# A change to a kernel

A Trainium2 kernel in Tile for eight cores. Each change is traced through the code before it is run; then its result is given, and at the end why.

## The inputs

From the reference program:

~~~python
kernel_name = 'mk_decoder_preln_d1_seqx_r4_e86fe8'
~~~

The reference program's inputs, by name, type and shape, before any split over the cores:

~~~text
x: bfloat16 [16, 256, 512]
fside_S2_0: bfloat16 [256]
ctx_2048: bfloat16 [16, 256, 512]
L0_attn_w_qkv: bfloat16 [1536, 512]
L0_attn_w_proj: bfloat16 [512, 512]
L0_xattn_k: bfloat16 [32, 512]
L0_ffn_gate_w: bfloat16 [512, 1536]
L0_ffn_up_w: bfloat16 [512, 1536]
L0_ffn_down_w: bfloat16 [1536, 512]
L0_ffn_gate_scale: bfloat16 [1536]
L0_ffn_up_scale: bfloat16 [1536]
L0_ffn_down_scale: bfloat16 [512]
~~~

## The kernel

This version passes the check below.

~~~python
import concourse.bass as bass
import concourse.tile as tile
from concourse import mybir
BF = mybir.dt.bfloat16
F32 = mybir.dt.float32
U16 = mybir.dt.uint16
OP = mybir.AluOpType
AF = mybir.ActivationFunctionType
AX = mybir.AxisListType
GROUP = [list(range(8))]
MAGIC = 12582912.0
SCALE = 32.0 ** -0.5
NEG = -9000000000000000.0
EPS = 1e-5
def input_shard_spec():
    cores = ("core_a", "core_b", "hbm")
    return {
        "x": (cores, None, None),
        "ctx_2048": (cores, None, None),
        "L0_ffn_gate_w": (None, cores),
        "L0_ffn_up_w": (None, cores),
        "L0_ffn_down_w": (None, cores),
        "L0_ffn_gate_scale": (cores,),
        "L0_ffn_up_scale": (cores,),
        "L0_ffn_down_scale": (cores,),
    }
def rev(ap):
    (ps, pn), (s, n) = ap.ap
    return bass.AP(tensor=ap.tensor, offset=ap.offset + s * (n - 1), ap=[[ps, pn], [-s, n]])
class Op:
    def __init__(self, eng, dur, fn, r=(), w=(), acq=(), rel=(), lat=0.0, alt=None):
        self.eng, self.dur, self.fn, self.r, self.w, self.acq, self.rel, self.lat = eng, dur, fn, r, w, acq, rel, lat
        self.alts = [(eng, dur)] + ([alt] if alt else [])
HOP = {"PE": 0.2, "ACT": 0.25, "DVE": 0.15, "POOL": 0.2, "SP": 0.0}
def schedule(ops, slots):
    writer, readers = {}, {}
    for o in ops:
        deps = set()
        for k in o.r:
            if k in writer:
                deps.add(writer[k])
        for k in o.w:
            if k in writer:
                deps.add(writer[k])
            deps.update(readers.get(k, ()))
        o.deps = [d for d in deps if d is not o]
        for k in o.r:
            readers.setdefault(k, []).append(o)
        for k in o.w:
            writer[k] = o
            readers[k] = []
        o.succ, o.prio = [], 0.0
        for d in o.deps:
            d.succ.append(o)
    for o in reversed(ops):
        o.prio = o.dur + o.lat + max((HOP[o.eng] * (c.eng != o.eng) + c.prio for c in o.succ), default=0.0)
    free = dict.fromkeys(HOP, 0.0)
    pool = {k: [0.0] * n for k, n in slots.items()}
    left = {o: len(o.deps) for o in ops}
    ready = [o for o in ops if not o.deps]
    for o in ops:
        o.at = 0.0
    order = []
    while ready:
        best = None
        for o in ready:
            t0, ok = o.at, True
            for k in set(o.acq):
                n = o.acq.count(k)
                p = sorted(pool[k])
                if len(p) < n:
                    ok = False
                    break
                t0 = max(t0, p[n - 1])
            if not ok:
                continue
            _, t, eng, dur = min((max(t0, free[e]) + d, max(t0, free[e]), e, d) for e, d in o.alts)
            if best is None or (t, -o.prio) < best[:2]:
                best = (t, -o.prio, o, eng, dur)
        assert best is not None, ("no slot left", {k: len(v) for k, v in pool.items()}, [(o.eng, o.w, o.acq) for o in ready][:12], len(order), [(o.eng, o.w) for o in order[-40:]])
        t, _, o, o.eng, o.dur = best
        ready.remove(o)
        order.append(o)
        o.start = t
        end = t + o.dur
        free[o.eng] = end
        for k in o.acq:
            p = pool[k]
            p.remove(min(p))
        for k in o.rel:
            pool[k].append(end + HOP[o.eng])
        for c in o.succ:
            c.at = max(c.at, end + o.lat + HOP[o.eng])
            left[c] -= 1
            if left[c] == 0:
                ready.append(c)
    assert len(order) == len(ops)
    print("MODEL", max(o.start + o.dur for o in ops), {e: round(sum(o.dur for o in ops if o.eng == e)) for e in HOP})
    return sorted(order, key=lambda o: o.start)
def kernel(tc, ins, outs):
    nc = tc.nc
    V, S, G, PE, SP = nc.vector, nc.scalar, nc.gpsimd, nc.tensor, nc.sync
    x, ctx, skip = ins["x"], ins["ctx_2048"], ins["fside_S2_0"]
    wqkv, wproj, kf = ins["L0_attn_w_qkv"], ins["L0_attn_w_proj"], ins["L0_xattn_k"]
    gw, uw, dw = ins["L0_ffn_gate_w"], ins["L0_ffn_up_w"], ins["L0_ffn_down_w"]
    out = outs[0]
    from contextlib import ExitStack
    with ExitStack() as es:
        const = es.enter_context(tc.sbuf_pool(name="const", bufs=1))
        work = es.enter_context(tc.sbuf_pool(name="work", bufs=2))
        small = es.enter_context(tc.sbuf_pool(name="small", bufs=4))
        late = es.enter_context(tc.sbuf_pool(name="late", bufs=2))
        psum = es.enter_context(tc.tile_pool(name="psum", bufs=2, space=bass.MemoryType.PSUM))
        dram = es.enter_context(tc.tile_pool(name="dram", bufs=1, space=bass.MemoryType.DRAM))
        def ps(tag, shape, dt=F32):
            t = psum.tile([128, 512], F32, name="ps_" + tag, tag=tag, bufs=2 if tag == "x" else 6)
            n = 1
            for s in shape[1:]:
                n *= s
            a = t[:]
            if dt == BF:
                a = a.bitcast(BF)
            a = a[:, 0:n]
            if len(shape) == 3:
                a = a.rearrange("p (a b) -> p a b", a=shape[1])
            elif len(shape) == 4:
                a = a.rearrange("p (a b c) -> p a b c", a=shape[1], b=shape[2])
            return a
        ops = []
        def op(eng, dur, fn, **kw):
            ops.append(Op(eng, dur, fn, **kw))
        def copy(o, out, in_):
            if o.eng == "ACT":
                S.copy(out=out, in_=in_)
            else:
                V.tensor_copy(out, in_)
        ones = const.tile([128, 128], BF, name="ones")
        V.memset(ones[:], 1.0)
        ident = const.tile([128, 128], BF, name="ident")
        G.affine_select(out=ident[:], in_=ones[:], pattern=[[-1, 128]], compare_op=OP.is_equal, fill=0.0, base=0, channel_multiplier=1)
        mhalf = const.tile([128, 4], F32, name="mhalf")
        V.memset(mhalf[:], -0.5)
        mask = const.tile([128, 4, 128], BF, name="mask")
        sel = const.tile([128, 4, 128], BF, name="sel")
        xp = const.tile([128, 4, 512], BF, name="xp")
        cp = const.tile([128, 4, 512], BF, name="cp")
        skp = const.tile([128, 4], BF, name="skp")
        swt = const.tile([128, 2], F32, name="swt")
        isw = const.tile([128, 2], F32, name="isw")
        sswq = const.tile([128, 1], F32, name="sswq")
        wT = const.tile([128, 4, 2048], BF, name="wT")
        xqT = const.tile([128, 4, 2, 2, 128], BF, name="xqT")
        mv1 = const.tile([128, 4, 2], F32, name="mv1")
        ng1 = const.tile([128, 4], F32, name="ng1")
        am1 = const.tile([128, 4], F32, name="am1")
        rs1 = const.tile([128, 4], F32, name="rs1")
        dq1 = const.tile([128, 4], F32, name="dq1")
        mu1 = const.tile([128, 4], F32, name="mu1")
        kpad = dram.tile([32, 640], BF, name="kpad")
        xrep = dram.tile([2, 8, 2, 16, 512], BF, name="xrep")
        def transposes(dst, src, idn):
            for a in range(4):
                PE.transpose(dst[:, a, :], src[:, a * 128:(a + 1) * 128], idn)
        def big():
            TX = late.tile([128, 2, 4, 512], BF, name="TX", tag="TX", bufs=4)
            return TX[:].rearrange("p z h l -> p (z h l)")
        def wscale(pt, wi, cnt):
            tot = small.tile([128, 1], F32, name="tot")
            V.tensor_reduce(out=tot[:], in_=pt, axis=AX.X, op=OP.add)
            V.tensor_scalar(out=swt[:, wi:wi + 1], in0=tot[:], scalar1=1.0 / cnt, scalar2=1e-5, op0=OP.mult, op1=OP.max)
            V.reciprocal(isw[:, wi:wi + 1], swt[:, wi:wi + 1])
            if wi == 0:
                V.tensor_scalar(out=sswq[:], in0=swt[:, 0:1], scalar1=SCALE, scalar2=None, op0=OP.mult)
        def tround(src, wi):
            V.tensor_scalar(out=src, in0=src, scalar1=isw[:, wi:wi + 1], scalar2=192.0, op0=OP.mult, op1=OP.add)
            V.tensor_scalar(out=src, in0=src, scalar1=193.0, scalar2=191.0, op0=OP.min, op1=OP.max)
        def unshift(o, out, in_):
            if o.eng == "ACT":
                S.activation(out=out, in_=in_, func=AF.Copy, bias=-192.0)
            else:
                V.tensor_scalar(out=out, in0=in_, scalar1=-192.0, scalar2=None, op0=OP.add)
        def start_ops():
            st = {}
            def wraw(o, n=1):
                w = st["w", o // 6][:, 0:3072].rearrange("p (o c) -> p o c", c=512)
                return w[:, o % 6:o % 6 + n]
            def xn(t):
                return st["D"][:, 0:2048].rearrange("p (t b c) -> p t b c", t=2, b=2)[:, t]
            def lx(t):
                if t == 0:
                    st["D"] = big()
                for b in range(2):
                    SP.dma_start(out=xn(t)[:, b, :], in_=x[b, t * 128:t * 128 + 128, :])
            def lw(i):
                if i % 3 == 0:
                    st["w", i // 3] = big()
                SP.dma_start(out=wraw(2 * i, 2), in_=wqkv[i * 256:i * 256 + 256, :].rearrange("(o p) c -> p o c", p=128))
            def absw(i):
                st["abs", i] = st["D"][:, 2048 + 1024 * (i % 2):3072 + 1024 * (i % 2)].rearrange("p (o c) -> p o c", o=2)
                V.tensor_scalar(out=st["abs", i].bitcast(U16), in0=wraw(2 * i, 2).bitcast(U16), scalar1=0x7FFF, scalar2=None, op0=OP.bitwise_and)
            def sums(i):
                if i == 0:
                    st["pt"] = ps("x", [128, 512])
                for o in range(2):
                    PE.matmul(st["pt"], lhsT=ones[:], rhs=st["abs", i][:, o, :], start=(i == 0 and o == 0), stop=(i == 5 and o == 1))
            def tr(o):
                st["t", o] = ps("g", [128, 4, 128], BF)
                transposes(st["t", o], wraw(o)[:, 0, :], ident[:])
            def stats(t, b):
                q = 2 * t + b
                bs = small.tile([128, 6], F32, name="st")
                V.bn_stats(bs[:], xn(t)[:, b, :])
                V.bn_aggr(mv1[:, q, :], bs[:])
                V.tensor_scalar(out=ng1[:, q:q + 1], in0=mv1[:, q, 0:1], scalar1=-1.0, scalar2=None, op0=OP.mult)
                if b == 1:
                    V.tensor_scalar(out=rs1[:, q - 1:q + 1], in0=mv1[:, q - 1:q + 1, 1], scalar1=EPS, scalar2=None, op0=OP.add)
            def xc(q, n=1):
                return st["C"].bitcast(F32)[:, q * 512:(q + n) * 512].rearrange("p (q c) -> p q c", q=n)
            def cen(t, b):
                q = 2 * t + b
                if q == 0:
                    st["C"] = big()
                S.activation(out=xc(q)[:, 0], in_=xn(t)[:, b, :], func=AF.Identity, bias=ng1[:, q:q + 1])
            def pw(t):
                c = slice(2 * t, 2 * t + 2)
                G.tensor_tensor(out=rs1[:, c], in0=rs1[:, c], in1=mhalf[:, c], op=OP.pow)
            def am(t):
                c = slice(2 * t, 2 * t + 2)
                V.tensor_reduce(out=am1[:, c], in_=xc(2 * t, 2), axis=AX.X, op=OP.max, apply_absolute_value=True)
                V.tensor_mul(dq1[:, c], am1[:, c], rs1[:, c])
                V.tensor_scalar(out=dq1[:, c], in0=dq1[:, c], scalar1=1e-5, scalar2=1.0 / 127.0, op0=OP.max, op1=OP.mult)
                V.reciprocal(mu1[:, c], dq1[:, c])
                V.tensor_mul(mu1[:, c], mu1[:, c], rs1[:, c])
            def rnd(q):
                S.activation(out=xc(q)[:, 0], in_=xc(q)[:, 0], func=AF.Copy, scale=mu1[:, q:q + 1], bias=MAGIC)
            def deq(q):
                st["xq", q] = work.tile([128, 512], BF, name="xq")
                V.tensor_scalar(out=st["xq", q][:], in0=xc(q)[:, 0], scalar1=MAGIC, scalar2=dq1[:, q:q + 1], op0=OP.subtract, op1=OP.mult)
            def xtr(q):
                st["xt", q] = ps("g", [128, 4, 128], BF)
                transposes(st["xt", q], st["xq", q][:], ident[:])
            op("SP", 0.9, lambda: lx(0), w=[("xn", 0)], acq=["TX"], lat=2.0)
            for i in range(6):
                op("SP", 0.8, lambda i=i: lw(i), w=[("wraw", i), "dmaw"], acq=["TX"] if i % 3 == 0 else [], lat=2.0)
                if i == 2:
                    op("ACT", 1.3, lambda: None, w=["warm"])
            op("SP", 0.8, lambda: lx(1), r=["dmaw"], w=[("xn", 1), "dmaw"], lat=0.0)
            for t in range(2):
                for b in range(2):
                    q = 2 * t + b
                    op("DVE", 0.75, lambda t=t, b=b: stats(t, b), r=[("xn", t)] + ([("mv", q - 1)] if b else []), w=[("mv", q)])
                    op("ACT", 0.61, lambda t=t, b=b: cen(t, b), r=[("mv", q), "warm"], w=[("xc", q)], acq=["TX"] if q == 0 else [])
                op("POOL", 0.66, lambda t=t: pw(t), r=[("mv", 2 * t + 1)], w=[("rs1", t)])
                op("DVE", 1.45, lambda t=t: am(t), r=[("rs1", t), ("xc", 2 * t), ("xc", 2 * t + 1)] + (["wabs5"] if t else []), w=[("mu", t)], rel=["TX"] if t else [])
                for b in range(2):
                    q = 2 * t + b
                    op("ACT", 0.61, lambda q=q: rnd(q), r=[("mu", t)], w=[("xr", q)])
                    op("DVE", 0.4, lambda q=q: deq(q), r=[("xr", q)] + ([("xq", 2)] if q == 3 else []), w=[("xq", q)], acq=["xq"], rel=["TX"] if q == 3 else [])
                    op("PE", 0.35, lambda q=q: xtr(q), r=[("xq", q), "ident"], w=[("xqp", q)], acq=["g"], rel=["xq"])
                    ev = Op("ACT", 0.48, None, r=[("xqp", q)], w=[("xqT", t, b)], rel=["g"], alt=("DVE", 0.33))
                    ev.fn = lambda ev=ev, q=q, t=t, b=b: copy(ev, xqT[:, :, t, b, :], st["xt", q])
                    ops.append(ev)
            for i in range(6):
                op("DVE", 0.34, lambda i=i: absw(i), r=[("wraw", i), ("xn", 0)], w=[("abs", i)], acq=["wabs"])
                op("PE", 0.7, lambda i=i: sums(i), r=[("abs", i)], w=["pt"] + (["wabs5"] if i == 5 else []), acq=["x"] if i == 0 else [], rel=["wabs"])
            op("DVE", 1.1, lambda: wscale(st["pt"], 0, 1536 * 512.0), r=["pt"], w=["isw0"], rel=["x"])
            for i in (0, 2, 1, 3, 4, 5):
                op("DVE", 0.7, lambda i=i: tround(wraw(2 * i, 2), 0), r=["isw0", ("abs", i)], w=[("tern", i)])
            for o in (0, 1, 4, 5, 2, 3, 6, 7, 8, 9, 10, 11):
                op("PE", 0.3, lambda o=o: tr(o), r=[("tern", o // 2), "ident"], w=[("wtp", o), ("trs", o // 6)], acq=["g"], rel=["TX"] if o in (3, 11) else [])
                ev = Op("ACT", 0.48, None, r=[("wtp", o)], w=[("wT", o)], rel=["g"], alt=("DVE", 0.33))
                ev.fn = lambda ev=ev, o=o: unshift(ev, wT[:, :, o * 128:(o + 1) * 128], st["t", o])
                ops.append(ev)
        permI = const.tile([128, 128], BF, name="permI")
        zsel = const.tile([128, 2, 2, 16], BF, name="zsel")
        bsk = const.tile([128, 4, 8, 8, 2], BF, name="bsk")
        x2T = const.tile([128, 4, 4, 128], BF, name="x2T")
        red = const.tile([128, 16], BF, name="red")
        red2 = const.tile([128, 8, 2], BF, name="red2")
        skf = const.tile([128, 4], F32, name="skf")
        qT = const.tile([128, 4, 2, 2, 128], BF, name="qT")
        kT = const.tile([128, 4, 2, 2, 128], BF, name="kT")
        va = const.tile([128, 2, 2, 16, 33], BF, name="va")
        res = const.tile([128, 4, 512], F32, name="res")
        fwg = const.tile([128, 8, 1536], BF, name="fwg")
        fwd = const.tile([128, 8, 768], BF, name="fwd")
        aTs = [const.tile([128, 4, 2, 64, 2], BF, name="aT%d" % t) for t in range(2)]
        vTs = [const.tile([128, 2, 4, 128], BF, name="vT%d" % t) for t in range(2)]
        uss = [const.tile([128, 2, 512], BF, name="us%d" % t) for t in range(2)]
        G.memset(va[:, :, :, :, 32:33], 1.0)
        gut = fwg[:].rearrange("p r (m q) -> p (r m) q", m=16)
        dwt = fwd[:].rearrange("p r (c n) -> p c r n", c=12)
        def qkv_ops(t):
            def qk(which, dst, sc, c2):
                st = {}
                def mm():
                    st["p"] = ps("g", [128, 2, 256])
                    for ci in range(2):
                        o = which * 512 + (c2 + ci) * 128
                        for kc in range(4):
                            PE.matmul(st["p"][:, ci, :], lhsT=wT[:, kc, o:o + 128], rhs=xqT[:, kc, t].rearrange("p b n -> p (b n)"), start=(kc == 0), stop=(kc == 3))
                def ev():
                    S.activation(out=dst[:, c2:c2 + 2, t].rearrange("p c b n -> p c (b n)"), in_=st["p"], func=AF.Copy, scale=sc)
                key = (which, t, c2)
                op("PE", 1.02, mm, r=[("xqT", t, 0), ("xqT", t, 1), ("wT", which * 4 + c2), ("wT", which * 4 + c2 + 1)], w=[(key, "p")], acq=["g"])
                op("ACT", 0.57, ev, r=[(key, "p")], w=[("qk", which, t, c2), ("qk", which, t, c2 + 1)], rel=["g"])
            def vv(b):
                st = {}
                def mm():
                    st["p"] = ps("g", [128, 16, 32])
                    for kc in range(4):
                        PE.matmul(st["p"].rearrange("p h d -> p (h d)"), lhsT=xqT[:, kc, t, b, :], rhs=wT[:, kc, 1024:1536], start=(kc == 0), stop=(kc == 3))
                op("PE", 1.02, mm, r=[("xqT", t, b)] + [("wT", o) for o in range(8, 12)], w=[("vp", t, b)], acq=["g"])
                o = Op("DVE", 0.66, None, r=[("vp", t, b)], w=[("va", t, b)], rel=["g"], alt=("ACT", 0.57))
                def ev():
                    if o.eng == "ACT":
                        S.activation(out=va[:, t, b, :, 0:32], in_=st["p"], func=AF.Copy, scale=swt[:, 0:1])
                    else:
                        V.tensor_scalar(out=va[:, t, b, :, 0:32], in0=st["p"], scalar1=swt[:, 0:1], scalar2=None, op0=OP.mult)
                o.fn = ev
                ops.append(o)
            for c2 in (0, 2):
                qk(0, qT, sswq[:], c2)
                qk(1, kT, swt[:, 0:1], c2)
            vv(0)
            vv(1)
        def ln_ops(key, src, src_key, tag):
            st = {}
            def stats():
                bs = small.tile([128, 6], F32, name="st")
                st["mv"] = small.tile([128, 2], F32, name="mv")
                V.bn_stats(bs[:], src)
                V.bn_aggr(st["mv"][:], bs[:])
                st["rs"] = small.tile([128, 1], F32, name="rs")
                V.tensor_scalar(out=st["rs"][:], in0=st["mv"][:, 1:2], scalar1=EPS, scalar2=None, op0=OP.add)
            def rsq():
                G.tensor_tensor(out=st["rs"][:], in0=st["rs"][:], in1=mhalf[:, 0:1], op=OP.pow)
            def nbias():
                st["nb"] = small.tile([128, 1], F32, name="nb")
                V.tensor_scalar(out=st["nb"][:], in0=st["mv"][:, 0:1], scalar1=-1.0, scalar2=st["rs"][:], op0=OP.mult, op1=OP.mult)
            def apply():
                st["y"] = work.tile([128, 512], BF, name="ln_" + tag)
                S.activation(out=st["y"][:], in_=src, func=AF.Identity, bias=st["nb"][:], scale=st["rs"][:])
            op("DVE", 0.75, stats, r=[src_key], w=[(key, "mv")])
            op("POOL", 0.5, rsq, r=[(key, "mv")], w=[(key, "rs")])
            op("DVE", 0.13, nbias, r=[(key, "rs")], w=[(key, "nb")])
            op("ACT", 0.7, apply, r=[(key, "nb"), src_key], w=[(key, "y")], acq=["ln" + tag])
            return st
        def attn_ops(t, aT):
            nu = t + 1
            nchunk = 4 // nu
            def unit(b, u):
                st = {}
                K = ("unit", t, b, u)
                qkr = [("qk", w, tt, u * nchunk + c) for c in range(nchunk) for w, tt in [(0, t)] + [(1, x) for x in range(nu)]]
                def nm0():
                    st["nm"] = work.tile([128, 128], BF, name="nm")
                    G.memset(st["nm"][:], 0.0)
                op("POOL", 0.14, nm0, w=[(K, "nm0")], acq=["nm"])
                def scores(gp):
                    sps = [ps("g", [128, nchunk, nu, 128]) for _ in range(2)]
                    for sp in sps:
                        PE.matmul(sp[:, :, t, :], lhsT=ident[:], rhs=mask[:, 0:nchunk, :], start=True, stop=False, skip_group_check=True)
                    for ci in range(nchunk):
                        for gi, sp in enumerate(sps):
                            gs = slice(64 * gp + 32 * gi, 64 * gp + 32 * gi + 32)
                            PE.matmul(sp[:, ci], lhsT=qT[gs, u * nchunk + ci, t, b, :], rhs=kT[gs, u * nchunk + ci, 0:nu, b, :], start=False, stop=(ci == nchunk - 1), skip_group_check=True)
                    st["s", gp] = sps
                def rmax(gp, gi):
                    g = 2 * gp + gi
                    V.tensor_reduce(out=st["nm"][:, 32 * g + u * nchunk:32 * g + (u + 1) * nchunk], in_=st["s", gp][gi].rearrange("p c k m -> p c (k m)"), axis=AX.X, op=OP.max, negate=True)
                def nmt():
                    st["nmp"] = ps("g", [128, 128], BF)
                    PE.transpose(st["nmp"], st["nm"][:], ident[:])
                def nmc():
                    st["nmT"] = work.tile([128, 128], BF, name="nmT")
                    V.tensor_copy(st["nmT"][:], st["nmp"])
                def probs(gp):
                    if gp == 0:
                        st["pT"] = work.tile([128, 4, nchunk, nu, 128], BF, name="pT")
                    sps = [ps("g", [128, nchunk, nu, 128]) for _ in range(2)]
                    for ci in range(nchunk):
                        c = u * nchunk + ci
                        for mb in range(nu):
                            for gi, sp in enumerate(sps):
                                gs = slice(64 * gp + 32 * gi, 64 * gp + 32 * gi + 32)
                                PE.matmul(sp[:, ci, mb], lhsT=kT[gs, c, mb, b, :], rhs=qT[gs, c, t, b, :], start=True, stop=False, skip_group_check=True)
                            for gi, sp in enumerate(sps):
                                gs = slice(64 * gp + 32 * gi, 64 * gp + 32 * gi + 32)
                                PE.matmul(sp[:, ci, mb], lhsT=sel[gs, c, :], rhs=st["nmT"][gs, :], start=False, stop=True, skip_group_check=True)
                    st["e", gp] = sps
                def ex(gp, gi):
                    S.activation(out=st["pT"][:, 2 * gp + gi], in_=st["e", gp][gi], func=AF.Exp)
                def causal(g):
                    G.affine_select(out=st["pT"][:, g, :, t, :], in_=st["pT"][:, g, :, t, :], pattern=[[0, nchunk], [1, 128]], compare_op=OP.is_ge, fill=0.0, base=0, channel_multiplier=-1)
                def pv(half):
                    h0 = (u * nchunk + half * 2) * 4
                    p = ps("g", [128, 8, 33])
                    for hi in range(8):
                        c, g = (h0 + hi) // 4, (h0 + hi) % 4
                        for mb in range(nu):
                            PE.matmul(p[:, hi, :], lhsT=st["pT"][:, g, c - u * nchunk, mb, :], rhs=va[:, mb, b, h0 + hi, :], start=(mb == 0), stop=(mb == nu - 1))
                    st["pv", half] = p
                def norm(half):
                    h0 = (u * nchunk + half * 2) * 4
                    if u == 0 and half == 0:
                        avs[b] = work.tile([128, 16, 32], F32, name="av")
                    p = st["pv", half]
                    rc = small.tile([128, 8, 1], F32, name="rc")
                    V.reciprocal(rc[:], p[:, :, 32:33])
                    V.tensor_tensor(out=avs[b][:, h0:h0 + 8, :], in0=p[:, :, 0:32], in1=rc[:].to_broadcast([128, 8, 32]), op=OP.mult)
                for gp in range(2):
                    op("PE", 0.77 if t == 0 else 0.51, lambda gp=gp: scores(gp), r=qkr + [(K, "nm0"), "mask"], w=[(K, "s", gp)], acq=["g", "g"])
                    for gi in range(2):
                        op("DVE", 0.6, lambda gp=gp, gi=gi: rmax(gp, gi), r=[(K, "s", gp), (K, "nm0")], w=[(K, "nm", gp, gi)], rel=["g"])
                op("PE", 0.12, nmt, r=[(K, "nm", gp, gi) for gp in range(2) for gi in range(2)], w=[(K, "nmp")], acq=["g"], rel=["nm"])
                op("DVE", 0.13, nmc, r=[(K, "nmp")], w=[(K, "nmT")], acq=["nmT"], rel=["g"])
                for gp in range(2):
                    op("PE", 0.6, lambda gp=gp: probs(gp), r=qkr + [(K, "nmT"), "sel"] + ([(K, "e", 0)] if gp else []), w=[(K, "e", gp)], acq=["g", "g"] + ([] if gp else ["pT"]), rel=["nmT"] if gp else [])
                    for gi in range(2):
                        op("ACT", 0.48, lambda gp=gp, gi=gi: ex(gp, gi), r=[(K, "e", gp)], w=[(K, "p", gp, gi), "table"], rel=["g"])
                        op("POOL", 0.5 if t == 0 else 0.35, lambda g=2 * gp + gi: causal(g), r=[(K, "p", gp, gi)], w=[(K, "pc", gp, gi)])
                for half in range(nchunk // 2):
                    last = half == nchunk // 2 - 1
                    op("PE", 0.5 if t == 0 else 0.9, lambda half=half: pv(half), r=[(K, "pc", gp, gi) for gp in range(2) for gi in range(2)] + [("va", x, b) for x in range(nu)], w=[(K, "pv", half)], acq=["g"], rel=["pT"] if last else [])
                    op("DVE", 0.5, lambda half=half: norm(half), r=[(K, "pv", half)], w=[("av", t, b, u * nchunk // 2 + half)], acq=["av"] if u == 0 and half == 0 else [], rel=["g"])
            avs = {}
            def fin(b):
                st = {}
                def quant():
                    avf = avs[b][:].rearrange("p h d -> p (h d)")
                    dq = small.tile([128, 1], F32, name="dq")
                    V.tensor_reduce(out=dq[:], in_=avf, axis=AX.X, op=OP.max, apply_absolute_value=True)
                    V.tensor_scalar(out=dq[:], in0=dq[:], scalar1=1e-5, scalar2=1.0 / 127.0, op0=OP.max, op1=OP.mult)
                    mu = small.tile([128, 1], F32, name="mu")
                    V.reciprocal(mu[:], dq[:])
                    V.tensor_scalar(out=avf, in0=avf, scalar1=mu[:], scalar2=MAGIC, op0=OP.mult, op1=OP.add)
                    st["aq"] = work.tile([128, 512], BF, name="aq")
                    V.tensor_scalar(out=st["aq"][:], in0=avf, scalar1=MAGIC, scalar2=dq[:], op0=OP.subtract, op1=OP.mult)
                def tr():
                    st["p"] = ps("g", [128, 4, 128], BF)
                    transposes(st["p"], st["aq"][:], ident[:])
                K = ("fin", t, b)
                op("DVE", 1.6, quant, r=[("av", t, b, i) for i in range(2)], w=[(K, "aq")], acq=["aq"], rel=["av"])
                op("PE", 0.3, tr, r=[(K, "aq")], w=[(K, "p")], acq=["g"], rel=["aq"])
                o = Op("ACT", 0.48, None, r=[(K, "p")], w=[("aT", t, b)], rel=["g"], alt=("DVE", 0.4))
                o.fn = lambda: copy(o, aT[:, :, :, :, b], st["p"].rearrange("p k (h n) -> p k h n", h=2))
                ops.append(o)
            for b in range(2):
                for u in range(nu):
                    unit(b, u)
                fin(b)
        def proj_ops(t, aT, vT, us, hh):
            st = {}
            q = t * 2 + hh
            K = ("proj", q)
            def mm():
                st["p"] = ps("g", [128, 512])
                for kc in range(4):
                    PE.matmul(st["p"], lhsT=aT[:, kc, hh].rearrange("p n b -> p (n b)"), rhs=wT[:, kc, 1536:2048], start=(kc == 0), stop=(kc == 3))
            def add():
                V.scalar_tensor_tensor(out=res[:, q, :], in0=st["p"], scalar=swt[:, 1:2], in1=xp[:, q, :], op0=OP.mult, op1=OP.add)
            op("PE", 1.02, mm, r=[("aT", t, 0), ("aT", t, 1), "wp"], w=[(K, "p")], acq=["g"])
            op("DVE", 0.66, add, r=[(K, "p"), "xp"], w=[("res", q)], rel=["g"])
            ln = ln_ops(K, res[:, q, :], ("res", q), "v")
            def tr():
                st["t"] = ps("g", [128, 4, 128], BF)
                transposes(st["t"], ln["y"][:], permI[:])
            def ux():
                G.tensor_tensor(out=us[:, hh, :], in0=ln["y"][:], in1=cp[:, q, :], op=OP.mult)
            op("PE", 0.3, tr, r=[(K, "y"), "permI"], w=[(K, "t")], acq=["g"])
            o = Op("ACT", 0.48, None, r=[(K, "t")], w=[("vT", q)], rel=["g"], alt=("DVE", 0.33))
            o.fn = lambda: copy(o, vT[:, hh], st["t"])
            ops.append(o)
            op("POOL", 1.1, ux, r=[(K, "y"), "cp"], w=[("us", q)], rel=["lnv"])
        loaded = {}
        def load_conv(q, e):
            h0 = q * 8 + e
            def go():
                TX = late.tile([128, 2, 4, 512], BF, name="TX", tag="TX", bufs=4)
                ka = kpad[:, :]
                SP.dma_start(out=TX[:, 0], in_=bass.AP(tensor=ka.tensor, offset=ka.offset + h0 * 640, ap=[[1, 128], [1280, 4], [1, 512]]))
                xa = xrep[:, :, :, :, :]
                SP.dma_start(out=TX[:, 1].rearrange("p h l -> p (h l)"), in_=bass.AP(tensor=xa.tensor, offset=xa.offset + e * 16 * 8192 + q * 2048, ap=[[0, 8], [8192, 16], [1, 2048]]))
                loaded[q, e] = TX
            op("SP", 3.2, go, r=["kpad", "xrep"], w=[("TX", q, e)], acq=["TX"], lat=2.5)
        def conv_ops(t, vT, us, hh):
            q = t * 2 + hh
            st = {}
            K = ("conv", q)
            def kvs(o, a):
                if a == 0:
                    st["kv"] = late.tile([128, 4, 64, 16], BF, name="kv")
                (V if o.eng == "DVE" else G).tensor_tensor(out=st["kv"][:, a].rearrange("p (j i) h -> p j i h", i=8), in0=vT[:, hh, a].rearrange("p (i h) -> p i h", i=8).unsqueeze(1).to_broadcast([128, 8, 8, 16]), in1=x2T[:, q, a].rearrange("p (j h) -> p j h", j=8).unsqueeze(2).to_broadcast([128, 8, 8, 16]), op=OP.mult)
            def skipm():
                st["gp"] = ps("g", [128, 512])
                PE.matmul(st["gp"], lhsT=bsk[:, q].rearrange("p h j b -> p (h j b)"), rhs=us[:, hh, :], start=True, stop=True)
            def skipx():
                st["w2"] = work.tile([128, 512], BF, name="w2", bufs=1)
                V.tensor_tensor(out=st["w2"][:], in0=st["gp"], in1=cp[:, q, :], op=OP.mult)
            def skipa():
                st["xo"] = ps("x", [128, 512])
                PE.matmul(st["xo"], lhsT=ident[:], rhs=st["w2"][:], start=True, stop=True, skip_group_check=True)
            def conv(h):
                TX, kv = loaded[q, h % 2], st["kv"]
                y = ps("g", [128, 512])
                for a in range(4):
                    PE.matmul(y[:, 0:512 - a * 128], lhsT=kv[:, a].rearrange("p n (b h) -> p (n b) h", b=2)[:, :, h], rhs=TX[:, 0, h // 2, a * 128:512], start=(a == 0), stop=(a == 3))
                st["y", h] = y
            def evac(h):
                st["yb", h] = work.tile([128, 512], BF, name="yb", bufs=3)
                S.copy(out=st["yb", h][:], in_=rev(st["y", h]))
            def mulx(h):
                z = work.tile([128, 512], BF, name="z", bufs=5)
                V.tensor_tensor(out=z[:], in0=st["yb", h][:], in1=loaded[q, h % 2][:, 1, h // 2, :], op=OP.mult)
                st["z", h] = z
            def zsum(e):
                for h in range(e, 8, 2):
                    g = slice(h // 2 * 32, h // 2 * 32 + 32)
                    PE.matmul(st["xo"][g, :], lhsT=zsel[:, e].rearrange("p h j -> p (h j)"), rhs=st["z", h][:], start=False, stop=True, skip_group_check=True)
            def resid():
                V.tensor_tensor(out=res[:, q, :], in0=res[:, q, :], in1=st["xo"], op=OP.add)
            for a in range(4):
                o = Op("DVE", 0.58, None, r=[("vT", q), ("x2T", q)] + ([(K, "kv", 0)] if a else []), w=[(K, "kv", a)], acq=[] if a else ["kv"], alt=("POOL", 2.2))
                o.fn = lambda o=o, a=a: kvs(o, a)
                ops.append(o)
            op("PE", 0.26, skipm, r=[("us", q), "bsk"], w=[(K, "gp")], acq=["g"])
            op("DVE", 0.6, skipx, r=[(K, "gp"), "cp"], w=[(K, "w2")], acq=["w2"], rel=["g"])
            op("PE", 0.26, skipa, r=[(K, "w2")], w=[(K, "xo"), (K, "xo0")], acq=["x"], rel=["w2"])
            for e in range(2):
                load_conv(q, e)
            for e in range(2):
                for h in range(e, 8, 2):
                    last = h == 7
                    op("PE", 0.64, lambda h=h: conv(h), r=[(K, "kv", a) for a in range(4)] + [("TX", q, e), (K, "xo0")], w=[(K, "y", h), "convs"], acq=["g"], rel=["kv"] if last else [])
                    op("ACT", 0.48, lambda h=h: evac(h), r=[(K, "y", h)], w=[(K, "yb", h), "evs"], acq=["yb"], rel=["g"])
                    op("DVE", 0.34, lambda h=h: mulx(h), r=[(K, "yb", h)], w=[(K, "z", h), "zz"], acq=["z"], rel=["yb"] + (["TX"] if h >= 6 else []))
                op("PE", 0.35, lambda e=e: zsum(e), r=["zsel"] + [(K, "z", h) for h in range(e, 8, 2)], w=[(K, "xo")], rel=["z"] * 4)
            op("DVE", 0.6, resid, r=[(K, "xo")], w=[("res", q)], rel=["x"])
        def ffn_ops(t):
            st = {}
            K = ("ffn", t)
            def ln3(hh):
                q = t * 2 + hh
                lk = ("ln3", q)
                ln = ln_ops(lk, res[:, q, :], ("res", q), "y")
                def tr():
                    st["t", hh] = ps("g", [128, 4, 128], BF)
                    transposes(st["t", hh], ln["y"][:], ident[:])
                def ev():
                    if "yT" not in st:
                        st["yT"] = late.tile([128, 4, 2, 128], BF, name="yT")
                    copy(o, st["yT"][:, :, hh, :], st["t", hh])
                op("PE", 0.3, tr, r=[(lk, "y")], w=[(lk, "t")], acq=["g"], rel=["lny"])
                o = Op("ACT", 0.48, ev, r=[(lk, "t")] + ([(K, "yT", 0)] if hh else []), w=[(K, "yT", hh)], acq=["yT"] if hh == 0 else [], rel=["g"], alt=("DVE", 0.33))
                ops.append(o)
            def gu(c2, w):
                p = ps("g", [128, 2, 256])
                for ci in range(2):
                    for kc in range(4):
                        PE.matmul(p[:, ci, :], lhsT=gut[:, :, (w * 4 + kc) * 12 + c2 + ci], rhs=st["yT"][:, kc].rearrange("p h n -> p (h n)"), start=(kc == 0), stop=(kc == 3))
                st[c2, w] = p
            def silu(c2):
                st["sg", c2] = work.tile([128, 2, 256], F32, name="sg")
                S.activation(out=st["sg", c2][:], in_=st[c2, 0], func=AF.Silu)
            def mulu(c2):
                if "hT" not in st:
                    st["hT"] = late.tile([128, 12, 256], BF, name="hT")
                V.tensor_tensor(out=st["hT"][:, c2:c2 + 2, :], in0=st[c2, 1], in1=st["sg", c2][:], op=OP.mult)
            def down(hh, part, c0, n):
                if part == 0 and c0 == 0:
                    st["d", hh] = ps("x", [128, 512])
                for c in range(part * 4, part * 4 + 4):
                    PE.matmul(st["d", hh][:, c0:c0 + n].rearrange("p (r n) -> p r n", n=64), lhsT=st["hT"][:, c, hh * 128:(hh + 1) * 128], rhs=dwt[:, c, c0 // 64:(c0 + n) // 64], start=(c == 0), stop=(c == 11))
            def outp(hh, c0, n):
                if c0 == 0:
                    st["fo", hh] = late.tile([128, 512], BF, name="fo", bufs=4)
                V.tensor_tensor(out=st["fo", hh][:, c0:c0 + n], in0=st["d", hh][:, c0:c0 + n], in1=res[:, t * 2 + hh, c0:c0 + n], op=OP.add)
            for hh in range(2):
                ln3(hh)
            for c2 in range(0, 12, 2):
                op("PE", 1.02, lambda c2=c2: gu(c2, 0), r=[(K, "yT", 0), (K, "yT", 1), "fw"] + ([(K, "u", c2 - 4)] if c2 >= 4 else []), w=[(K, "g", c2)], acq=["g"])
                op("ACT", 0.48, lambda c2=c2: silu(c2), r=[(K, "g", c2), "table"], w=[(K, "sg", c2)], acq=["sg"], rel=["g"])
                op("PE", 1.02, lambda c2=c2: gu(c2, 1), r=[(K, "g", c2)], w=[(K, "u", c2)], acq=["g"], rel=["yT"] if c2 == 10 else [])
                op("DVE", 0.7, lambda c2=c2: mulu(c2), r=[(K, "sg", c2), (K, "u", c2)] + ([(K, "hT", 0)] if c2 else []), w=[(K, "hT", c2)], acq=[] if c2 else ["hT"], rel=["g", "sg"])
            sends = []
            for hh in range(2):
                parts = [(0, 256), (256, 256)] if t == 1 and hh == 1 else [(0, 512)]
                for c0, n in parts:
                    for part in range(3):
                        op("PE", 1.02 * n / 512, lambda hh=hh, part=part, c0=c0, n=n: down(hh, part, c0, n), r=[(K, "hT", c2) for c2 in range(0, 4 * part + 4, 2)], w=[(K, "d", hh)], acq=["x"] if part == 0 and c0 == 0 else [], rel=["hT"] if hh == 1 and part == 2 and c0 + n == 512 else [])
                    op("DVE", 0.6 * n / 512, lambda hh=hh, c0=c0, n=n: outp(hh, c0, n), r=[(K, "d", hh)], w=[(K, "fo", hh, c0)], rel=["x"] if c0 + n == 512 else [])
                    sends.append(lambda hh=hh, c0=c0, n=n: op("POOL", 1.0, lambda: stage_out(t, hh, c0, n, st["fo", hh]), r=[(K, "fo", hh, c0), (("ln3", 2), "rs"), (("ln3", 3), "rs")], w=["out"], lat=12.0 - 6.0 * t))
            return sends
        def stage_out(t, hh, c0, n, fo):
            ev = wT[:].rearrange("p k n -> p (k n)")[:, hh * 4096 + 8 * c0:hh * 4096 + 8 * c0 + 8 * n].rearrange("p (r n) -> p r n", r=8)
            with tc.collective(replica_groups=GROUP, shared_outs=[ev], sems=1) as cc:
                inc = cc.remote_dma_broadcast_einops(ev, fo[:, c0:c0 + n], remote_sem=cc.sems[0], repeat="R p f -> S p R f")
                cc.wait_inc(cc.sems[0], inc, acquire=[ev])
            ov = out[:, :, :].rearrange("(r b) d l -> b d r l", b=2)
            for b in range(2):
                SP.dma_start(out=ov[b, t * 128 + hh * 64:t * 128 + hh * 64 + 64, :, c0:c0 + n], in_=ev[b:128:2])
        def const_ops():
            def perm():
                G.tensor_copy(permI[:].rearrange("p (j b h) -> p h j b", j=8, h=8, b=2), ident[:].rearrange("p (h j b) -> p h j b", b=2, h=8, j=8))
            def rd():
                with nc.allow_low_precision(reason="0/1 sums"):
                    V.tensor_reduce(out=red[:].rearrange("p (j b) -> p j b", b=2), in_=ident[:].rearrange("p (j i b) -> p j b i", i=8, b=2), axis=AX.X, op=OP.add)
                    V.tensor_reduce(out=red2[:], in_=ident[:].rearrange("p (h j b) -> p h b j", h=8, b=2), axis=AX.X, op=OP.add)
                V.tensor_copy(skf[:], skp[:])
            def zs():
                G.memset(zsel[:], 0.0)
                for h2 in range(2):
                    G.tensor_copy(zsel[:, h2, h2, :], red[:])
            def bs(q):
                G.tensor_scalar(out=bsk[:, q], in0=red2[:].unsqueeze(2).to_broadcast([128, 8, 8, 2]), scalar1=skf[:, q:q + 1], scalar2=None, op0=OP.mult)
            def lx():
                for b in range(2):
                    SP.dma_start(out=xp[b:128:2], in_=x[b].rearrange("(q p) c -> p q c", p=64))
            def ls():
                with nc.allow_non_contiguous_dma(reason="small vectors"):
                    for b in range(2):
                        SP.dma_start(out=skp[b:128:2, :], in_=skip[:].rearrange("(q p) -> p q", p=64))
            def mk():
                G.memset(mask[:], 0.0)
                G.affine_select(out=mask[:], in_=mask[:], pattern=[[0, 4], [-1, 128]], compare_op=OP.is_ge, fill=NEG, base=0, channel_multiplier=1)
            def sl(g):
                G.affine_select(out=sel[32 * g:32 * g + 32], in_=ones[32 * g:32 * g + 32, :].unsqueeze(1).to_broadcast([32, 4, 128]), pattern=[[-1, 4], [0, 128]], compare_op=OP.is_equal, fill=0.0, base=0, channel_multiplier=1)
            st0 = {}
            def lk():
                st0["kl"] = work.tile([128, 512], BF, name="ln_v")[0:32, :]
                SP.dma_start(out=st0["kl"], in_=kf[:, :])
            def kz():
                st0["kr"] = work.tile([128, 16, 32], F32, name="av")[:].rearrange("p a b -> p (a b)").bitcast(BF)[0:32, 0:640]
                G.memset(st0["kr"], 0.0)
            def krev():
                V.tensor_copy(rev(st0["kr"][:, 0:512]), st0["kl"])
            def kst():
                SP.dma_start(out=kpad[:], in_=st0["kr"])
            def lc():
                for b in range(2):
                    SP.dma_start(out=cp[b:128:2], in_=ctx[b].rearrange("(q p) c -> p q c", p=64))
            def lr():
                for e in range(2):
                    for b in range(2):
                        SP.dma_start(out=xrep[e, :, b], in_=ctx[b].rearrange("(h e i) l -> e i h l", e=2, i=8)[e])
            op("POOL", 1.1, mk, w=["mask"])
            for g in range(4):
                op("POOL", 0.58, lambda g=g: sl(g), w=["sel"])
            op("SP", 0.5, lk, r=["dmaw"], w=["kl"], acq=["lnv"], lat=2.5)
            op("POOL", 0.2, kz, w=["kz"], acq=["av"])
            op("DVE", 0.2, krev, r=["kl", "kz"], w=["kr"], rel=["lnv"])
            op("SP", 0.5, kst, r=["kr"], w=["kpad"], lat=2.5, rel=["av"])
            op("SP", 1.6, lc, r=["dmaw"], w=["cp"], lat=2.5)
            op("SP", 3.2, lr, r=["dmaw"], w=["xrep"], lat=2.5)
            op("SP", 1.6, lx, r=["dmaw"], w=["xp"], lat=2.5)
            op("SP", 0.5, ls, r=["dmaw"], w=["skp"], lat=2.5)
            op("POOL", 0.57, perm, w=["permI"])
            op("DVE", 0.45, rd, r=["skp"], w=["red"])
            op("POOL", 0.4, zs, r=["red"], w=["zsel"])
            for q in range(4):
                op("POOL", 0.58, lambda q=q: bs(q), r=["red"], w=["bsk"])
            for q in range(4):
                st = {}
                def tr(q=q, st=st):
                    st["p"] = ps("g", [128, 4, 128], BF)
                    transposes(st["p"], cp[:, q, :], permI[:])
                op("PE", 0.3, tr, r=["cp", "permI", "ident"], w=[("cT", q)], acq=["g"])
                o = Op("ACT", 0.48, None, r=[("cT", q)], w=[("x2T", q)], rel=["g"], alt=("DVE", 0.33))
                o.fn = lambda o=o, q=q, st=st: copy(o, x2T[:, q], st["p"])
                ops.append(o)
        def wproj_ops():
            st = {}
            def load():
                st["w"] = late.tile([128, 4, 64, 16], BF, name="kv")[:].rearrange("p a n h -> p (a n h)").rearrange("p (z o c) -> p z o c", z=2, o=4)
                SP.dma_start(out=st["w"][:, 0], in_=wproj[:, :].rearrange("(o p) c -> p o c", p=128))
            def absw():
                V.tensor_scalar(out=st["w"][:, 1].bitcast(U16), in0=st["w"][:, 0].bitcast(U16), scalar1=0x7FFF, scalar2=None, op0=OP.bitwise_and)
            def sums():
                st["pt"] = ps("g", [128, 512])
                for o in range(4):
                    PE.matmul(st["pt"], lhsT=ones[:], rhs=st["w"][:, 1, o, :], start=(o == 0), stop=(o == 3))
            def tern():
                wscale(st["pt"], 1, 512 * 512.0)
                tround(st["w"][:, 0], 1)
            def tr(o):
                st[o] = ps("g", [128, 4, 128], BF)
                transposes(st[o], st["w"][:, 0, o, :], ident[:])
            op("SP", 1.6, load, r=["dmaw"], w=["wpr"], lat=2.5, acq=["kv"])
            op("DVE", 0.6, absw, r=["wpr"], w=["wpa"])
            op("PE", 1.02, sums, r=["wpa"], w=["wps"], acq=["g"])
            op("DVE", 2.1, tern, r=["wps"], w=["wpt"], rel=["g"])
            for o in range(4):
                op("PE", 0.3, lambda o=o: tr(o), r=["wpt"], w=[("wpp", o)], acq=["g"], rel=["kv"] if o == 3 else [])
                ev = Op("ACT", 0.48, None, r=[("wpp", o)], w=["wp"], rel=["g"], alt=("DVE", 0.33))
                ev.fn = lambda ev=ev, o=o: unshift(ev, wT[:, :, (12 + o) * 128:(13 + o) * 128], st[o])
                ops.append(ev)
        def fw_ops():
            st = {}
            def load():
                fraw = late.tile([128, 12, 256], BF, name="hT")[:].rearrange("p a b -> p (a b)")[:, 0:2304].rearrange("p (w n) -> p w n", w=3)
                fs = late.tile([128, 4, 2, 128], BF, name="yT")[:].rearrange("p a b c -> p (a b c)")
                st.update(fraw=fraw, fsc=fs[:, 0:384].rearrange("p (w n) -> p w n", w=2), dsc=fs[:, 384:448])
                SP.dma_start(out=fraw[:, 0, :].rearrange("p (k n) -> p k n", k=4), in_=gw[:, :].rearrange("(k p) n -> p k n", p=128))
                SP.dma_start(out=fraw[:, 1, :].rearrange("p (k n) -> p k n", k=4), in_=uw[:, :].rearrange("(k p) n -> p k n", p=128))
                SP.dma_start(out=fraw[:, 2, :], in_=dw[:, :].rearrange("(p k) n -> p (k n)", k=12))
                SP.dma_start(out=st["fsc"][:, 0, :], in_=ins["L0_ffn_gate_scale"][:].unsqueeze(0).to_broadcast([128, 192]))
                SP.dma_start(out=st["fsc"][:, 1, :], in_=ins["L0_ffn_up_scale"][:].unsqueeze(0).to_broadcast([128, 192]))
                SP.dma_start(out=st["dsc"], in_=ins["L0_ffn_down_scale"][:].unsqueeze(0).to_broadcast([128, 64]))
            def r1():
                st["fg"] = late.tile([128, 12, 256], BF, name="hT")[:].rearrange("p a b -> p (a b)")[:, 0:2304].rearrange("p (w n) -> p w n", w=3)
                V.tensor_scalar(out=st["fg"].bitcast(U16), in0=st["fraw"].bitcast(U16), scalar1=0x7F80, scalar2=None, op0=OP.bitwise_and)
                V.tensor_scalar(out=st["fg"], in0=st["fg"], scalar1=2.0 ** -6, scalar2=24.0, op0=OP.max, op1=OP.mult)
            def r2(o, w, fn):
                (V if o.eng == "DVE" else G).tensor_tensor(out=st["fraw"][:, w], in0=st["fraw"][:, w], in1=st["fg"][:, w], op=fn)
            def sc(o, w):
                E = V if o.eng == "DVE" else G
                if w == 0:
                    st["fr"] = late.tile([128, 4, 64, 16], BF, name="kv")[:].rearrange("p a n h -> p (a n h)")
                fraw, fsc, fr = st["fraw"], st["fsc"], st["fr"]
                frg = fr[:, 0:1536].rearrange("p (m w k c) -> p m w k c", w=2, k=4, c=12)
                if w < 2:
                    E.tensor_tensor(out=frg[:, :, w].rearrange("p m k c -> p k m c"), in0=fraw[:, w, :].rearrange("p (k m c) -> p k m c", k=4, c=12), in1=fsc[:, w, :].rearrange("p (m c) -> p m c", c=12).unsqueeze(1).to_broadcast([128, 4, 16, 12]), op=OP.mult)
                else:
                    E.tensor_tensor(out=fr[:, 1536:2304].rearrange("p (c n) -> p c n", c=12), in0=fraw[:, 2, :].rearrange("p (c n) -> p c n", c=12), in1=st["dsc"].unsqueeze(1).to_broadcast([128, 12, 64]), op=OP.mult)
            def gather():
                with tc.collective(replica_groups=GROUP, shared_outs=[fwg[:], fwd[:]], sems=1) as cc:
                    inc = cc.remote_dma_broadcast_einops(fwg[:], st["fr"][:, 0:1536], remote_sem=cc.sems[0], repeat="R p f -> S p R f")
                    inc += cc.remote_dma_broadcast_einops(fwd[:], st["fr"][:, 1536:2304], remote_sem=cc.sems[0], repeat="R p f -> S p R f")
                    cc.wait_inc(cc.sems[0], inc, acquire=[fwg[:], fwd[:]])
            op("SP", 3.4, load, r=["dmaw"], w=["fraw"], lat=2.5, acq=["hT", "yT"])
            op("DVE", 1.3, r1, r=["fraw"], w=["fg"], acq=["hT"])
            for w in range(3):
                for fn in (OP.add, OP.subtract):
                    o = Op("DVE", 0.45, None, r=["fg"], w=[("fraw", w)], alt=("POOL", 1.7))
                    o.fn = lambda o=o, w=w, fn=fn: r2(o, w, fn)
                    ops.append(o)
            for w in range(3):
                o = Op("DVE", 0.6, None, r=[("fraw", w)] + (["fr"] if w else []), w=["fr"], acq=[] if w else ["kv"], rel=["hT", "hT", "yT"] if w == 2 else [], alt=("POOL", 1.7))
                o.fn = lambda o=o, w=w: sc(o, w)
                ops.append(o)
            op("POOL", 1.5, gather, r=["fr"], w=["fw"], lat=12.0, rel=["kv"])
        start_ops()
        qkv_ops(0)
        qkv_ops(1)
        const_ops()
        attn_ops(0, aTs[0])
        wproj_ops()
        fw_ops()
        for hh in range(2):
            proj_ops(0, aTs[0], vTs[0], uss[0], hh)
        attn_ops(1, aTs[1])
        for hh in range(2):
            proj_ops(1, aTs[1], vTs[1], uss[1], hh)
        for t in range(2):
            for hh in range(2):
                conv_ops(t, vTs[t], uss[t], hh)
        for send in ffn_ops(0) + ffn_ops(1):
            send()
        slots = {"g": 6, "x": 2, "nm": 2, "nmT": 2, "pT": 2, "av": 2, "aq": 2, "xq": 2, "lnv": 2, "lny": 2, "kv": 2, "w2": 1, "yb": 3, "z": 5, "TX": 4, "sg": 2, "yT": 2, "hT": 2, "wabs": 2}
        ET = mybir.EngineType
        with tc.manual_schedule(engines={ET.PE, ET.Activation, ET.DVE, ET.Pool, ET.SP}):
            for o in schedule(ops, slots):
                o.fn()
~~~

## The check

Each version is built for the chip and then run in the instruction-level simulator with its race detector on. The run must end, and the outputs must be finite and agree with the reference within bounds. A version can fail by a data race, a semaphore race, a deadlock, NaN or inf, wrong values, a read of memory that it has not written, or a refusal by the build. The simulator fills memory that was never written with NaN and refuses most reads of bytes that still belong to an earlier tile. Tile gives a tile its slot at its first write; tiles of one tag take their slots in the order in which the code first writes them, while other ready work may be reordered; a deadlock over slots is found when the kernel is built.

## Change 1, to the kernel above

~~~diff
--- before.py
+++ after.py
@@ -1,6 +1,7 @@
 import concourse.bass as bass
 import concourse.tile as tile
 from concourse import mybir
+from concourse.libnrt import PhysicalAddress, get_dma_mask_from_physical, logical_to_physical_core_id
 BF = mybir.dt.bfloat16
 F32 = mybir.dt.float32
 U16 = mybir.dt.uint16
@@ -8,6 +9,7 @@
 AF = mybir.ActivationFunctionType
 AX = mybir.AxisListType
 GROUP = [list(range(8))]
+NSEND = 5
 MAGIC = 12582912.0
 SCALE = 32.0 ** -0.5
 NEG = -9000000000000000.0
@@ -590,13 +592,29 @@
                     for part in range(3):
                         op("PE", 1.02 * n / 512, lambda hh=hh, part=part, c0=c0, n=n: down(hh, part, c0, n), r=[(K, "hT", c2) for c2 in range(0, 4 * part + 4, 2)], w=[(K, "d", hh)], acq=["x"] if part == 0 and c0 == 0 else [], rel=["hT"] if hh == 1 and part == 2 and c0 + n == 512 else [])
                     op("DVE", 0.6 * n / 512, lambda hh=hh, c0=c0, n=n: outp(hh, c0, n), r=[(K, "d", hh)], w=[(K, "fo", hh, c0)], rel=["x"] if c0 + n == 512 else [])
-                    sends.append(lambda hh=hh, c0=c0, n=n: op("POOL", 1.0, lambda: stage_out(t, hh, c0, n, st["fo", hh]), r=[(K, "fo", hh, c0), (("ln3", 2), "rs"), (("ln3", 3), "rs")], w=["out"], lat=12.0 - 6.0 * t))
+                    sends.append(lambda hh=hh, c0=c0, n=n: op("POOL", 1.0, lambda: stage_out(t, hh, c0, n, st["fo", hh]), r=[(K, "fo", hh, c0), (("ln3", 2), "rs"), (("ln3", 3), "rs")], w=["out"], acq=["TX", "TX"] if t == 0 and hh == 0 else [], lat=4.0))
             return sends
+        cc = {"sent": 0}
         def stage_out(t, hh, c0, n, fo):
-            ev = wT[:].rearrange("p k n -> p (k n)")[:, hh * 4096 + 8 * c0:hh * 4096 + 8 * c0 + 8 * n].rearrange("p (r n) -> p r n", r=8)
-            with tc.collective(replica_groups=GROUP, shared_outs=[ev], sems=1) as cc:
-                inc = cc.remote_dma_broadcast_einops(ev, fo[:, c0:c0 + n], remote_sem=cc.sems[0], repeat="R p f -> S p R f")
-                cc.wait_inc(cc.sems[0], inc, acquire=[ev])
+            k = cc["sent"]
+            if k == 0:
+                wf = wT[:].rearrange("p k n -> p (k n)")
+                cc["ev"] = [wf[:, 0:4096], wf[:, 4096:8192], big(), big()]
+                cc["scope"] = tc.collective(replica_groups=GROUP, shared_outs=[wT[:]] + cc["ev"][2:], sems=NSEND)
+                cc["on"] = cc["scope"].__enter__()
+            ev = cc["ev"][2 * t + hh][:, 8 * c0:8 * c0 + 8 * n].rearrange("p (r n) -> p r n", r=8)
+            on = cc["on"]
+            for arm in tc.SwitchCoreId([mybir.EngineType.Pool]):
+                me = arm.logical % 8
+                phys = [logical_to_physical_core_id(arm.logical - me + r, arm.node_id_4) for r in range(8)]
+                pa = PhysicalAddress.from_phys(phys[0], node_id=arm.node_id_4)
+                masks = [get_dma_mask_from_physical(p, phys[0]) for p in phys]
+                on.remote_dma(ev[:, me], fo[:, c0:c0 + n], remote_sem=on.sems[k], pid=pa.pnc, routing_id=pa.rid, dma_engine_mask=masks[me])
+                if me == 0:
+                    on.wait_inc(on.sems[k], sum(bin(m).count("1") for m in masks), acquire=[ev])
+            cc["sent"] += 1
+            if cc["sent"] == NSEND:
+                cc["scope"].__exit__(None, None, None)
             ov = out[:, :, :].rearrange("(r b) d l -> b d r l", b=2)
             for b in range(2):
                 SP.dma_start(out=ov[b, t * 128 + hh * 64:t * 128 + hh * 64 + 64, :, c0:c0 + n], in_=ev[b:128:2])
~~~

### Trace

1. Diff order.
- Import hunk: adds `PhysicalAddress`, `get_dma_mask_from_physical` and `logical_to_physical_core_id`, all host-side names.
- Constant hunk: adds `NSEND = 5`, a count of semaphores.
- Send op: the first send (t=0, hh=0) gains `acq=["TX", "TX"]`, and `lat` becomes 4.0.
- `stage_out`: the five broadcast scopes become one open scope with five semaphores. Destinations become the two halves of `wT` and two `big()` tiles of tag TX. A Pool-only core switch sends each core's block to `phys[0]`. Only the arm with `me == 0` waits. The SP stores to `out` stay outside the switch.

2. Number of sends. For t=0 `parts` is `[(0, 512)]` for both hh, giving 2. For t=1, hh=0 gives 1 and hh=1 gives `(0, 256), (256, 256)`, 2. The total is 5, equal to `NSEND`, so `__exit__` runs in the fifth call. Every send has `w=["out"]`, so the model orders them as listed: k=0 is (0,0), k=1 is (0,1), k=2 is (1,0), k=3 and 4 are (1,1). k=0 is the op with the TX acquire, and it runs the two `big()` calls.

3. Could the model or Tile run out of TX slots? `start_ops` takes four: D, `w` 0, `w` 1 and C. The releases are `am(1)`, `deq(3)`, `tr(3)` and `tr(11)`, so all four return. `load_conv` takes eight, and h=6 and h=7 of each q release eight. Send 0 reads `("ln3", 2)` and `("ln3", 3)` "rs", which follow `resid` of q=2 and q=3. Its `fo` follows `resid` of q=0 and q=1. All conv loads are therefore finished when two slots are taken. No later op acquires TX, so the missing release strands nobody.

4. Does any live reader of `wT` meet an incoming write? Its last readers are the `proj_ops` matmuls for q=2 and 3, which feed `res`, then conv and ln3 "rs". Send 0 is behind them locally. A peer may be ahead of core 0, so cross-core protection rests on the scope's entry with `shared_outs=[wT[:]] + cc["ev"][2:]`. Its handshake is not printed; the passing version relied on the same construct with a similar list.

5. Shapes. `big()` is 2*4*512 = 4096 bf16 elements per partition. Each destination is 4096 wide, and the slice `8*c0 : 8*c0+8*n` is 0:4096 for n=512, and 0:2048 then 2048:4096 for the two halves. The view is [128, 8, n], `ev[:, me]` is [128, n], and `fo[:, c0:c0+n]` is [128, n]. The eight `me` values fill eight disjoint blocks. The store source `ev[b:128:2]` is [64, 8, n] against `ov` [64, 8, n]. These agree.

6. Source lifetime. Four `fo` tiles are made with `bufs=4`, so none is reused while a send reads it. The split tile has distinct column ranges, c0=0 and c0=256.

7. Semaphores on core 0. Each k has its own `on.sems[k]`. The wait is for the sum of set bits over eight masks, and core r sends with `masks[r]`. If each engine in a mask posts one increment, the sum is exactly the full count, and no two sends share a semaphore. The Trainium skill states that only a DMA's full increment means its data has landed, and the wait is for the full sum. How `remote_dma` counts is not printed. No premature wait shows.

8. Cores 1 to 7. The switch's arms fall into eight kinds by `me`. In an arm with me=3 the only work is `on.remote_dma(ev[:, me], ..., pid=pa.pnc, ...)`, and `pa` is built from `phys[0]`. The bytes land in core 0's SBUF, not core 3's. No sender names a destination other than `phys[0]`. Before the change, `remote_dma_broadcast_einops(... repeat="R p f -> S p R f")` filled `ev` on every core.

9. Do those cores still read `ev`? The loop `for b in range(2): SP.dma_start(out=ov[...], in_=ev[b:128:2])` lies outside the `for arm` body, after the scope test, so every core issues it. For k=0 and k=1 on core 3 the source is `wT`, which holds transposed ternary weights: finite, but not the result. For k=2 to 4 the source is a `big()` tile that nothing on core 3 has written.

10. What lies in those bytes? The slot came from the TX ring, last written by `load_conv` tiles (Toeplitz rows and `xrep`). On cores 1 to 7 the new tile's only apparent writer is a `remote_dma` whose real target is elsewhere, so the bytes still hold an earlier tile's data. The check refuses such a read. Could `acquire=[ev]` pass ownership there? It is under `if me == 0:`, so no. Could `shared_outs` mark them as written? Those lines are not printed.

11. Would the check notice if the read were allowed? Cores 1 to 7 would then put weights and stale conv operands in their own `out`: finite and wrong. Whether the comparison reads `out` from every core or only from core 0 is not shown. On core 0 the result is complete. The deliberate `me == 0` wait fits a comparison of core 0 alone, so a pass stays open.

12. Other places. Pool neighbours: the sends queue after the ln3 `pow` ops, as their reads require, so the wait on core 0 does not hold up its own last ln3. Peers' sends do not depend on core 0's result, only on its entry, so no cycle shows. `__exit__` after the fifth send precedes the last two SP stores, but those follow core 0's acquire, and nothing later writes `ev`. The switch covers Pool only, and the remote sends and the wait stand on Pool. Its legality under `manual_schedule` is not printed.

13. Weighing. Counts, shapes, slots and the wait on core 0 hold together. The fault found is the SP store on seven cores from `ev` tiles that those cores never receive. For t=1 that reads a TX slot still holding conv data, met before any final comparison; wrong values on those cores would come after it. Against this stands the chance that the scope marks `shared_outs` as written and that only core 0's output is compared. The forecast is a refused read of another tile's data, held with moderate confidence.

Verdict before the run: it reads memory that it has not written, or goes out of bounds (chance of passing: 45 in 100).

### Result

The version read memory that it had not written, or went out of bounds.

~~~text
concourse.bass_interp.WorkerFailure: Worker process crashed during simulation: 2 (exit code 1), 4 (exit code 1), 6 (exit code 1)
Worker 2 raised RuntimeError: Attempt to read data for sbuf tensor TX_1908 (id: 236) accessed memory that's potentially conflicting with
- TX_1360 (line 482, id: 135)
(The other workers' errors are in this exception's `raised`, and on stderr.)
~~~

## Why change 1 failed

Another version passed the same check. Against the failing version:

~~~diff
--- before.py
+++ after.py
@@ -592,14 +592,18 @@
                     for part in range(3):
                         op("PE", 1.02 * n / 512, lambda hh=hh, part=part, c0=c0, n=n: down(hh, part, c0, n), r=[(K, "hT", c2) for c2 in range(0, 4 * part + 4, 2)], w=[(K, "d", hh)], acq=["x"] if part == 0 and c0 == 0 else [], rel=["hT"] if hh == 1 and part == 2 and c0 + n == 512 else [])
                     op("DVE", 0.6 * n / 512, lambda hh=hh, c0=c0, n=n: outp(hh, c0, n), r=[(K, "d", hh)], w=[(K, "fo", hh, c0)], rel=["x"] if c0 + n == 512 else [])
-                    sends.append(lambda hh=hh, c0=c0, n=n: op("POOL", 1.0, lambda: stage_out(t, hh, c0, n, st["fo", hh]), r=[(K, "fo", hh, c0), (("ln3", 2), "rs"), (("ln3", 3), "rs")], w=["out"], acq=["TX", "TX"] if t == 0 and hh == 0 else [], lat=4.0))
+                    sends.append(lambda hh=hh, c0=c0, n=n: op("POOL", 1.0, lambda: stage_out(t, hh, c0, n, st["fo", hh]), r=[(K, "fo", hh, c0), "ev"], w=["out"], lat=4.0))
             return sends
         cc = {"sent": 0}
+        evs = []
+        def landing():
+            evs.append(big())
+            V.memset(evs[-1], 0.0)
         def stage_out(t, hh, c0, n, fo):
             k = cc["sent"]
             if k == 0:
                 wf = wT[:].rearrange("p k n -> p (k n)")
-                cc["ev"] = [wf[:, 0:4096], wf[:, 4096:8192], big(), big()]
+                cc["ev"] = [wf[:, 0:4096], wf[:, 4096:8192]] + evs
                 cc["scope"] = tc.collective(replica_groups=GROUP, shared_outs=[wT[:]] + cc["ev"][2:], sems=NSEND)
                 cc["on"] = cc["scope"].__enter__()
             ev = cc["ev"][2 * t + hh][:, 8 * c0:8 * c0 + 8 * n].rearrange("p (r n) -> p r n", r=8)
@@ -773,7 +777,10 @@
         for t in range(2):
             for hh in range(2):
                 conv_ops(t, vTs[t], uss[t], hh)
-        for send in ffn_ops(0) + ffn_ops(1):
+        sends = ffn_ops(0) + ffn_ops(1)
+        for _ in range(2):
+            op("DVE", 1.2, landing, r=[(("ln3", 2), "rs"), (("ln3", 3), "rs")], w=["ev"], acq=["TX"])
+        for send in sends:
             send()
         slots = {"g": 6, "x": 2, "nm": 2, "nmT": 2, "pT": 2, "av": 2, "aq": 2, "xq": 2, "lnv": 2, "lny": 2, "kv": 2, "w2": 1, "yb": 3, "z": 5, "TX": 4, "sg": 2, "yT": 2, "hT": 2, "wabs": 2}
         ET = mybir.EngineType
~~~

On cores 1 to 7 the SP store reads a landing tile that nothing on that core has filled. In `stage_out`, `cc["ev"]` ends in `big(), big()`, two fresh TX tiles with no local write. Every arm sends to `pid=pa.pnc`, and `pa` is built from `phys[0]`, so the bytes land only on core 0. Yet `SP.dma_start(out=ov[...], in_=ev[b:128:2])` stands after the switch and runs on every core.

For k=0 and k=1 the source is `wT`, which has been written. From k=2 (t=1) it is a TX tile. On worker 2 the slot still belonged to `TX_1360`, made at line 482, which is the `late.tile` call in `load_conv`, and the read of `TX_1908` was refused. The message names no instruction; the store is the only printed reader of these tiles. In the passing kernel all `ev` lay in `wT`, and the broadcast filled it on every core.

`landing` takes each tile, writes it with `V.memset(evs[-1], 0.0)` and makes every send depend on `"ev"`, so the slot changes owner locally first. That silences the refusal: cores 1 to 7 then store zeros from the landing tiles and, for t=0, weights from `wT`, neither of them the result.

The rule comes from the check and the message. On a chip the store would likely put stale operands into outputs whose values the passing version does not get right either; not run.

The trace in hindsight. The forecast was right, by the right cause. Steps 8 to 10 decided it: all sends aim at `phys[0]`, the store runs everywhere, and the slot last held a `load_conv` tile. Step 12 is false in "the remote sends and the wait stand on Pool": `wait_inc` here only declares a count and executes nothing on Pool. For the same reason step 1 is false in "Only the arm with `me == 0` waits": that arm only announces the count, and the wait falls on the later accesses to `ev`, after the join on every core. Step 10 asked whether `acquire=[ev]` helps the other cores: after the join a dependent waits for the largest count over the arms, but a count writes no bytes there. The result settles step 10's doubt about `shared_outs`: listing the tiles did not mark them as written. The passing version settles step 11's: it has the same second fault, wrong stores on seven cores, and passes. Steps 4 and 7 rested on lines not printed.

To carry over. When a broadcast becomes a send to one core, list every later reader of the landing buffer that still runs on all cores, and check that each has a local write to that tile first.
